# Node phase on the tensor engine: loop variables of the paired bias and product matmuls renamed in `nodes_pe`

A Trainium2 kernel in raw Bass, reviewed for correctness before it was run.

## The reference

~~~python
import numpy as np
import jax
import jax.numpy as jnp
def _softmax(x, axis=-1):
    return jax.nn.softmax(x, axis=axis)
def _gelu(x):
    return jax.nn.gelu(x, approximate=True)
def _silu(x):
    return jax.nn.silu(x)
def _sigmoid(x):
    return jax.nn.sigmoid(x)
def _layernorm(x, axis=-1, eps=1e-05):
    m = jnp.mean(x, axis=axis, keepdims=True)
    v = jnp.var(x, axis=axis, keepdims=True)
    return (x - m) / jnp.sqrt(v + eps)
def _scatter_add(tgt, idx, src, axis=0):
    return tgt.at[idx].add(src)
def _segment_sum(src, seg, n):
    return jax.ops.segment_sum(src, seg, n)
kernel_name = 'mk_gnn_resnorm_d4_gnn_r64_58393f'
def setup_inputs(seed: int=0):
    np.random.seed(seed)
    _w = jnp.asarray
    def _rec_inputs():
        import jax
        import jax.numpy as jnp
        _gk = jax.random.key(seed)
        x = -0.0005121 + 1.001 * jax.random.normal(jax.random.fold_in(_gk, 1), (100000, 64), jnp.float32)
        src = jax.random.randint(jax.random.fold_in(_gk, 2), (25000,), 0, 100000, jnp.int32)
        dst = jnp.minimum((100000 * jax.random.uniform(jax.random.fold_in(_gk, 3), (25000,)) ** 2.0).astype(jnp.int32), 99999)
        _o = jnp.argsort(dst, stable=True)
        src = src[_o]
        dst = dst[_o]
        edge_attr_64 = 4.59472e-05 + 1.00006 * jax.random.normal(jax.random.fold_in(_gk, 12), (25000, 64), jnp.float32)
        return (x, src, dst, edge_attr_64)
    x, src, dst, edge_attr_64 = _rec_inputs()
    def _L0_gnn_setup():
        import jax, jax.numpy as jnp
        import numpy as np
        N_NODES = 50000
        N_EDGES = 12500
        HID = 64
        ALPHA = 0.5
        EPS = 0.1
        key = jax.random.key(seed)
        k1, k2, k3, k4 = jax.random.split(key, 4)
        h = jax.random.normal(k1, (N_NODES, HID), dtype=jnp.float32)
        gate_w = jax.random.normal(k2, (2 * HID, 1), dtype=jnp.float32) * 0.05
        gate_b = jnp.zeros((1,), dtype=jnp.float32)
        src = jax.random.randint(k3, (N_EDGES,), 0, N_NODES, dtype=jnp.int64 if jax.config.jax_enable_x64 else jnp.int32)
        dst = jax.random.randint(k4, (N_EDGES,), 0, N_NODES, dtype=jnp.int64 if jax.config.jax_enable_x64 else jnp.int32)
        return {'h': h, 'gate_w': gate_w, 'gate_b': gate_b, 'src': src, 'dst': dst}
    _L0_gnn_all = _L0_gnn_setup()
    _L0_gnn_in = {k: v for k, v in _L0_gnn_all.items() if k in ('gate_w', 'gate_b')}
    del _L0_gnn_all
    def _L1_gnn_setup():
        import jax, jax.numpy as jnp
        import numpy as np
        N_NODES = 50000
        N_EDGES = 12500
        def gat_layer(x, src, dst, W, a_s, a_d, b, concat):
            N = x.shape[0]
            H, C = a_s.shape
            h = (x @ W).reshape(N, H, C)
            alpha_s = jnp.einsum('nhc,hc->nh', h, a_s)
            alpha_d = jnp.einsum('nhc,hc->nh', h, a_d)
            logits = jax.nn.leaky_relu(alpha_s[src] + alpha_d[dst], 0.2)
            m = jax.ops.segment_max(logits, dst, num_segments=N)
            e = jnp.exp(logits - m[dst])
            s = jax.ops.segment_sum(e, dst, num_segments=N)
            a = e / s[dst]
            out = jax.ops.segment_sum(h[src] * a[:, :, None], dst, num_segments=N)
            out = out.reshape(N, H * C) if concat else out.mean(axis=1)
            return out + b
        key = jax.random.key(seed)
        ks = jax.random.split(key, 10)
        in_c, hid, heads, out_c = (64, 64, 2, 64)
        x = jax.random.normal(ks[0], (N_NODES, in_c), dtype=jnp.float32)
        edge_index = jax.random.randint(ks[1], (2, N_EDGES), 0, N_NODES, dtype=jnp.int64)
        sc = lambda f: 1.0 / np.sqrt(f)
        W1 = jax.random.normal(ks[2], (in_c, heads * hid), dtype=jnp.float32) * sc(in_c)
        as1 = jax.random.normal(ks[3], (heads, hid), dtype=jnp.float32) * sc(hid)
        ad1 = jax.random.normal(ks[4], (heads, hid), dtype=jnp.float32) * sc(hid)
        b1 = jnp.zeros((heads * hid,), dtype=jnp.float32)
        W2 = jax.random.normal(ks[5], (heads * hid, heads * out_c), dtype=jnp.float32) * sc(heads * hid)
        as2 = jax.random.normal(ks[6], (heads, out_c), dtype=jnp.float32) * sc(out_c)
        ad2 = jax.random.normal(ks[7], (heads, out_c), dtype=jnp.float32) * sc(out_c)
        b2 = jnp.zeros((out_c,), dtype=jnp.float32)
        return {'x': x, 'edge_index': edge_index, 'W1': W1, 'as1': as1, 'ad1': ad1, 'b1': b1, 'W2': W2, 'as2': as2, 'ad2': ad2, 'b2': b2}
    _L1_gnn_all = _L1_gnn_setup()
    _L1_gnn_in = {k: v for k, v in _L1_gnn_all.items() if k in ('W1', 'as1', 'ad1', 'b1', 'W2', 'as2', 'ad2', 'b2')}
    del _L1_gnn_all
    def _L2_gnn_setup():
        import jax, jax.numpy as jnp
        import numpy as np
        N_NODES = 50000
        N_EDGES = 12500
        FEAT_DIM = 64
        key = jax.random.key(seed)
        k1, k2, k3 = jax.random.split(key, 3)
        x = jax.random.normal(k1, (N_NODES, FEAT_DIM), dtype=jnp.float32)
        beta = jnp.ones((1,), dtype=jnp.float32)
        row_index = jnp.sort(jax.random.randint(k2, (N_EDGES,), 0, N_NODES, dtype=jnp.int32))
        col_index = jax.random.randint(k3, (N_EDGES,), 0, N_NODES, dtype=jnp.int32)
        return {'x': x, 'beta': beta, 'row_index': row_index, 'col_index': col_index}
    _L2_gnn_all = _L2_gnn_setup()
    _L2_gnn_in = {k: v for k, v in _L2_gnn_all.items() if k in ('beta',)}
    del _L2_gnn_all
    def _L3_gnn_setup():
        import jax, jax.numpy as jnp
        import numpy as np
        N_NODES = 100000
        N_EDGES = 1250000
        D = 64
        key = jax.random.key(seed)
        ks = jax.random.split(key, 8)
        x = jax.random.normal(ks[0], (N_NODES, D), dtype=jnp.float32)
        edge_index = jax.random.randint(ks[1], (2, N_EDGES), 0, N_NODES, dtype=jnp.int64)
        edge_attr = jax.random.normal(ks[2], (N_EDGES, D), dtype=jnp.float32)
        s = 1.0 / np.sqrt(D)
        Wl = jax.random.uniform(ks[3], (D, D), jnp.float32, -s, s)
        bl = jax.random.uniform(ks[4], (D,), jnp.float32, -s, s)
        Wn = jax.random.uniform(ks[5], (D, D), jnp.float32, -s, s)
        bn = jax.random.uniform(ks[6], (D,), jnp.float32, -s, s)
        return {'x': x, 'edge_index': edge_index, 'edge_attr': edge_attr, 'Wl': Wl, 'bl': bl, 'Wn': Wn, 'bn': bn}
    _L3_gnn_all = _L3_gnn_setup()
    _L3_gnn_in = {k: v for k, v in _L3_gnn_all.items() if k in ('Wl', 'bl', 'Wn', 'bn')}
    del _L3_gnn_all
    return {'x': x, 'src': src, 'dst': dst, 'edge_attr_64': edge_attr_64, 'L0_gnn_gate_w': _L0_gnn_in['gate_w'], 'L0_gnn_gate_b': _L0_gnn_in['gate_b'], 'L1_gnn_W1': _L1_gnn_in['W1'], 'L1_gnn_as1': _L1_gnn_in['as1'], 'L1_gnn_ad1': _L1_gnn_in['ad1'], 'L1_gnn_b1': _L1_gnn_in['b1'], 'L1_gnn_W2': _L1_gnn_in['W2'], 'L1_gnn_as2': _L1_gnn_in['as2'], 'L1_gnn_ad2': _L1_gnn_in['ad2'], 'L1_gnn_b2': _L1_gnn_in['b2'], 'L2_gnn_beta': _L2_gnn_in['beta'], 'L3_gnn_Wl': _L3_gnn_in['Wl'], 'L3_gnn_bl': _L3_gnn_in['bl'], 'L3_gnn_Wn': _L3_gnn_in['Wn'], 'L3_gnn_bn': _L3_gnn_in['bn']}
def reference(x, src, dst, edge_attr_64, L0_gnn_gate_w, L0_gnn_gate_b, L1_gnn_W1, L1_gnn_as1, L1_gnn_ad1, L1_gnn_b1, L1_gnn_W2, L1_gnn_as2, L1_gnn_ad2, L1_gnn_b2, L2_gnn_beta, L3_gnn_Wl, L3_gnn_bl, L3_gnn_Wn, L3_gnn_bn):
    import jax
    import jax.numpy as jnp
    def _L0_gnn_ref(h, gate_w, gate_b, src, dst):
        import jax, jax.numpy as jnp
        import numpy as np
        N_NODES = 50000
        N_EDGES = 12500
        HID = 64
        ALPHA = 0.5
        EPS = 0.1
        n_nodes = h.shape[0]
        n_edges = src.shape[0]
        deg = jax.ops.segment_sum(jnp.ones((n_edges,), h.dtype), dst, num_segments=n_nodes)
        norm = jnp.clip(deg, 1.0, None) ** (-0.5)
        b_node = jnp.zeros((n_nodes,), h.dtype)
        w_dst = gate_w[:h.shape[1], 0]
        w_src = gate_w[h.shape[1]:, 0]
        g = jnp.tanh(h[dst] @ w_dst + h[src] @ w_src + gate_b[0])
        e = g * (norm[dst] * norm[src] * ALPHA + (EPS - ALPHA) * b_node[dst] * b_node[src])
        z = jax.ops.segment_sum(h[src] * e[:, None], dst, num_segments=n_nodes)
        return z
    def _L1_gnn_ref(x, edge_index, W1, as1, ad1, b1, W2, as2, ad2, b2):
        import jax, jax.numpy as jnp
        import numpy as np
        N_NODES = 50000
        N_EDGES = 12500
        def gat_layer(x, src, dst, W, a_s, a_d, b, concat):
            N = x.shape[0]
            H, C = a_s.shape
            h = (x @ W).reshape(N, H, C)
            alpha_s = jnp.einsum('nhc,hc->nh', h, a_s)
            alpha_d = jnp.einsum('nhc,hc->nh', h, a_d)
            logits = jax.nn.leaky_relu(alpha_s[src] + alpha_d[dst], 0.2)
            m = jax.ops.segment_max(logits, dst, num_segments=N)
            e = jnp.exp(logits - m[dst])
            s = jax.ops.segment_sum(e, dst, num_segments=N)
            a = e / s[dst]
            out = jax.ops.segment_sum(h[src] * a[:, :, None], dst, num_segments=N)
            out = out.reshape(N, H * C) if concat else out.mean(axis=1)
            return out + b
        N = x.shape[0]
        loops = jnp.arange(N, dtype=edge_index.dtype)
        src = jnp.concatenate([edge_index[0], loops])
        dst = jnp.concatenate([edge_index[1], loops])
        h = gat_layer(x, src, dst, W1, as1, ad1, b1, concat=True)
        out = gat_layer(h, src, dst, W2, as2, ad2, b2, concat=False)
        return out
    def _L2_gnn_ref(x, beta, row_index, col_index):
        import jax, jax.numpy as jnp
        import numpy as np
        N_NODES = 50000
        N_EDGES = 12500
        FEAT_DIM = 64
        N = x.shape[0]
        eps = 1e-08
        xn = x * jax.lax.rsqrt(jnp.sum(x * x, axis=-1, keepdims=True) + eps)
        att = beta[0] * jnp.sum(xn[row_index] * xn[col_index], axis=-1)
        m = jax.ops.segment_max(att, row_index, num_segments=N)
        m = jnp.where(jnp.isfinite(m), m, 0.0)
        e = jnp.exp(att - m[row_index])
        denom = jax.ops.segment_sum(e, row_index, num_segments=N)
        alpha = e / jnp.maximum(denom[row_index], 1e-16)
        out = jax.ops.segment_sum(alpha[:, None] * x[col_index], row_index, num_segments=N)
        return out
    def _L3_gnn_ref(x, edge_index, edge_attr, Wl, bl, Wn, bn):
        import jax, jax.numpy as jnp
        import numpy as np
        N_NODES = 100000
        N_EDGES = 1250000
        D = 64
        src = edge_index[0]
        dst = edge_index[1]
        e_proj = edge_attr @ Wl + bl
        msg = jax.nn.relu(x[src] + e_proj)
        agg = jax.ops.segment_sum(msg, dst, num_segments=x.shape[0])
        return (x + agg) @ Wn + bn
    edge_index = jnp.stack([src, dst])
    x = _layernorm(x + _L0_gnn_ref(x, L0_gnn_gate_w, L0_gnn_gate_b, src, dst), axis=-1)
    x = _layernorm(x + _L1_gnn_ref(x, edge_index, L1_gnn_W1, L1_gnn_as1, L1_gnn_ad1, L1_gnn_b1, L1_gnn_W2, L1_gnn_as2, L1_gnn_ad2, L1_gnn_b2), axis=-1)
    x = _layernorm(x + _L2_gnn_ref(x, L2_gnn_beta, src, dst), axis=-1)
    x = _layernorm(x + _L3_gnn_ref(x, edge_index, edge_attr_64, L3_gnn_Wl, L3_gnn_bl, L3_gnn_Wn, L3_gnn_bn), axis=-1)
    return x
_drawn_inputs = setup_inputs
def setup_inputs(seed=0):
    import zlib
    import numpy as np
    out = dict(_drawn_inputs(seed))
    spreads = {'L1_gnn_b1': (0.0, 0.1), 'L1_gnn_b2': (0.0, 0.1)}
    factors = {'L1_gnn_ad1': 3.495, 'L1_gnn_ad2': 11.552, 'L3_gnn_bl': 5.354}
    for name, (base, spread) in spreads.items():
        noise = np.random.default_rng([zlib.crc32(name.encode()), seed]).standard_normal(out[name].shape)
        drawn = base * np.exp(spread * noise) if base else spread * noise
        out[name] = jnp.asarray(drawn.astype(out[name].dtype))
    for name, factor in factors.items():
        out[name] = (out[name] * factor).astype(out[name].dtype)
    return out
~~~

## The kernel before

This version deadlocked:

~~~text
DeadlockException: Deadlock detected!
simulate(): machine quiescent with 17 timeline(s) still parked — deadlock:
  core 0 I-2464: parked on SemWait { wait: SyncWait { sync_type: semaphore, id: 198, ant_name: Some("s_gate_stored0"), wait_mode: sem_ge_imm, wait_value: Some(416), wait_reg: None }, receive_overhead_ns: 8 }
  core 0 I-2675: parked on SemWait { wait: SyncWait { sync_type: semaphore, id: 123, ant_name: Some("s_node_terms"), wait_mode: sem_ge_imm, wait_value: Some(200), wait_reg: None }, receive_overhead_ns: 0 }
  core 0 I-3156: parked on SemWait { wait: SyncWait { sync_type: semaphore, id: 113, ant_name: Some("s_node_squares2"), wait_mode: sem_ge_imm, wait_value: Some(200), wait_reg: None }, receive_overhead_ns: 7 }
  core 0 I-3158: parked on DeviceAcquire { device: Engine { engine: DVE, component: WAIT_STAGE }, role: OTHER, parts: DeviceParts { mask: 65535, mode: 0 } }
  core 0 I-3161: parked on DeviceAcquire { device: Engine { engine: DVE, component: WAIT_STAGE }, role: OTHER, parts: DeviceParts { mask: 65535, mode: 0 } }
  core 0 I-4411: parked on SemWait { wait: SyncWait { sync_type: semaphore, id: 122, ant_name: Some("s_node_product"), wait_mode: sem_ge_imm, wait_value: Some(199), wait_reg: None }, receive_overhead_ns: 8 }
  core 0 I-4412: parked on DeviceAcquire { device: Engine { engine: Activation, component: WAIT_STAGE }, role: OTHER, parts: DeviceParts { mask: 65535, mode: 0 } }
[cut]
~~~

Parts that the change does not touch are left out, as marked.

~~~python
from contextlib import ExitStack
import concourse.bass as bass
from concourse import mybir
F32 = mybir.dt.float32
I32 = mybir.dt.int32
BF16 = mybir.dt.bfloat16
ALU = mybir.AluOpType
ACT = mybir.ActivationFunctionType
AX = mybir.AxisListType.X
NODES, EDGES, D, H = 100000, 25000, 64, 2
P = 125
NJ = NODES // P
ROWS = EDGES + NODES
J = EDGES // P
NC = 8
SPLIT = 112
ROWS_DONE = 2 * 16
PALL = 128
U = 2
EPS = 1e-5
START = (20, 40)
GROUPS = (0, 4, 9, 14, 19, 23, 25)
W1ROW, W2ROW = D + 5, 2 * D + 4
NW = W2ROW + 4 + D
SORT = 32768
LOW_BITS, SKIP_AT, SKIP, BASE, PAD_KEY = 15, 64768, 768, 256, 129600
assert EDGES <= 1 << LOW_BITS and ROWS <= PAD_KEY
FAR = 1 << 20
SCANS_BETWEEN = 2
FPS = 16
LOW = -1e38
# ... lines 32 to 55 left out
def skewed_by_two(eng, pairs_n, body):
    body(0, 0, True, False)
    for i in range(1, 4):
        body(i, i % 2, True, True)
    with eng.Fori(2, pairs_n // 2) as k:
        for q in range(2):
            body(2 * k + q, q, True, True)
    body(pairs_n, 0, False, True)
def skewed3(eng, pairs_n, body, chain=None):
    body(0, True, False, False)
    body(1, True, True, False)
    before = chain.n if chain else 0
    body(2, True, True, True)
    per = chain.n - before if chain else 0
    with eng.Fori(3, pairs_n) as i:
        if chain:
            total = chain.n
            chain.base, chain.n = (i - 3) * per + total, 0
        body(i, True, True, True)
        if chain:
            assert chain.n == per
    if chain:
        chain.base, chain.n = 0, total + (pairs_n - 3) * per
    body(pairs_n, False, True, True)
    body(pairs_n + 1, False, False, True)
def build(nc, x, src, dst, edge_attr, gate_w, gate_b, W1, as1, ad1, b1, W2, as2, ad2, b2, beta, Wl, bl, Wn, bn, out):
    ctx = ExitStack()
    with ctx:
        def sb(name, shape, dt=F32):
            return ctx.enter_context(nc.sbuf_tensor(name, shape, dt))
        def sem(name):
            return ctx.enter_context(nc.semaphore(name))
# ... lines 88 to 98 left out
        wa = sb("wa", [128, 4])
        node_w = sb("node_w", [128, NW])
        out_w = sb("out_w", [D, D])
        wn_pair = sb("wn_pair", [128, 128])
# ... lines 103 to 105 left out
        ones3 = sb("ones3", [3, 128], BF16)
        bias_parts = [sb(f"bias_parts{n}", [1, 3, w], BF16) for n, w in enumerate((D, D, NW))]
        node_bias = sb("node_bias", [128, 2 * NW], BF16)
        ones_pair = sb("ones_pair", [128, P], BF16)
        piece = sb("bias_part", [1, NW], BF16)
        rest = sb("bias_rest", [1, NW])
        wa_pair = sb("wa_pair", [128, 8])
        att1 = sb("att1", [128, 4, D])
# ... lines 114 to 116 left out
        wl_diag = sb("wl_diag", [128, 128])
        bias_row = sb("bias_row", [1, NW])
        r_x1 = [sb(f"r_x1{u}", [P, NC, W1ROW]) for u in range(U)]
        both_x_t = sb("x_t", [128, U * NC * P])
        x_t = [both_x_t[:, u * NC // 2 * P:(u + 1) * NC // 2 * P] for u in range(U)]
        row_mean = sb("row_mean", [128, 1])
        b1_col = sb("b1_col", [128, 1])
# ... lines 124 to 130 left out
        banks = ctx.enter_context(nc.psum_tensor("banks", [128, 8, 512], F32))
# ... lines 132 to 135 left out
        X1 = nc.dram_tensor("x1_rows", [ROWS, W1ROW], F32).ap()
        H2 = nc.dram_tensor("h2_rows", [ROWS, W2ROW], F32).ap()
        X2 = nc.dram_tensor("x2_rows", [ROWS, D], F32).ap()
        X3 = nc.dram_tensor("x3_rows", [ROWS, D], F32).ap()
        NORM = nc.dram_tensor("norm_rows", [NODES, 2], F32).ap()
        PLACES = nc.dram_tensor("edge_places", [2, EDGES], I32).ap()
        ED = nc.dram_tensor("x1_mixed_edge_rows", [EDGES, 2 * D], F32).ap()
        EP = nc.dram_tensor("edge_projections", [EDGES, D], F32).ap()
        SORTED = nc.dram_tensor("sorted_pairs", [2, SORT], I32).ap()
# ... lines 145 to 149 left out
        A = sb("edge_rows", [PALL, J * (W1ROW + D)])
# ... lines 151 to 184 left out
        def scatter(g, table, frm, idx, cols, done):
            for j in range(cols):
                g.indirect_dma_start(out=table, out_offset=bass.IndirectOffsetOnAxis(ap=idx[:, j:j + 1], axis=0),
                                     in_=frm[:, j, :] if len(frm.shape) == 3 else frm[:, j:j + 1], in_offset=None,
                                     bounds_check=last_row(g, table.shape[0]), oob_is_err=False).then_inc(done, 16)
        ALL = 16 * J
        s_ends, s_gx = sems("s_ends s_gx")
# ... lines 192 to 206 left out
        with nc.Block() as block:
            @block.sync
            def _(sp):
# ... lines 210 to 219 left out
                sp.wait_ge(s_made, 2)
                sp.dma_start(node_w[D:2 * D, :], node_w[0:D, :]).then_inc(s_wd, 16)
                for h in range(2):
                    for k in range(3):
                        sp.dma_start(node_bias[h * D + k:h * D + k + 1, :].rearrange("o (c f) -> o c f", f=NW),
                                     bias_parts[2][:, k].unsqueeze(1).to_broadcast([1, 2, NW])).then_inc(s_wd, 16)
                for h in range(2):
                    half = slice(h * D, h * D + D)
# ... lines 228 to 243 left out
            def _(dve):
# ... lines 245 to 250 left out
                dve.memset(dst_place_i_all, 0)
                dve.memset(ones_pair[:, :], 1.0)
                for t in (node_bias, w1_t_diag, wl_diag, wa_pair, wn_pair):
                    dve.memset(t[:, :], 0.0)
                dve.memset(wn_diag[:, :], 0.0).then_inc(s_made, 1)
# ... lines 256 to 281 left out
                dve.wait_ge(s_mixp, 2)
                y_cols = slice(W2ROW + 4, NW)
                v.link(dve.tensor_copy(heads_w[:, :], bank[3][:, 0:W2ROW]))
                v.link(dve.tensor_copy(node_w[0:D, 0:W2ROW], bank[1][0:D, 0:W2ROW]))
                v.link(dve.tensor_copy(node_w[0:D, W2ROW:W2ROW + 4], wa[0:D, :]))
                v.link(dve.tensor_tensor(node_w[0:D, y_cols], bank[1][0:D, W2ROW:W2ROW + D], ident[0:D, 0:D], ALU.add))
                centre(D, node_w[0:D, y_cols])
                v.link(dve.tensor_tensor(out_w[0:D, :], out_w[0:D, :], ident[0:D, 0:D], ALU.add))
                centre(D, out_w[0:D, :])
# ... lines 291 to 298 left out
                v.link(dve.memset(ones3[:, :], 1.0))
                for row, to, w in ((bn_row, bias_parts[0], D), (bl_row, bias_parts[1], D), (bias_row, bias_parts[2], NW)):
                    v.link(dve.tensor_copy(rest[:, 0:w], row[:, 0:w]))
                    for k in range(3):
# ... lines 303 to 309 left out
            def _(pe):
# ... lines 311 to 313 left out
                pe.wait_ge(s_w1sb, 1)
                pe.matmul(bank[3][:, 0:W2ROW], w1_t_diag[:, :], w2_ext[:, :], start=True, stop=True)
                for rows, w in ((bank[1][0:D, :], w1_t[:, :]), (bank[2][0:1, :], b1_col[:, :])):
                    pe.matmul(rows[:, 0:W2ROW], w, w2_ext[:, :], start=True, stop=True)
                    done = pe.matmul(rows[:, W2ROW:W2ROW + D], w, w2_mean[:, :], start=True, stop=True)
                done.then_inc(s_mixp, 1)
        def rowbuf(name, width, n=U):
            return [sb(f"{name}{u}", [P, NC, width]) for u in range(n)]
        def rowbuf_all(name, width):
            pair = [sb(f"{name}{u}", [PALL, NC, width]) for u in range(U)]
            return pair, [t[0:P] for t in pair]
        n_in, n_c, n_sq = rowbuf("n_in", D), rowbuf("n_c", D), rowbuf("n_sq", D)
        n_out_all, n_out = rowbuf_all("n_out", D)
        r_h2 = rowbuf("r_h2", W2ROW)
        r_x2_all, r_x2 = rowbuf_all("r_x2", D)
        r_x3, r_x3_all = r_x2, r_x2_all
        n_t = [sb(f"n_t{u}", [128, NC // 2 * P]) for u in range(U)]
        o1_t = sb("o1_t", [128, 4 * SORT // 128])
        n_mean, n_var, n_sd, n_r = ([sb(f"n_{n}{u}", [P, NC]) for u in range(U)] for n in ("mean", "var", "sd", "r"))
        n_var2, n_sd2, n_r2 = ([sb(f"n_{n}{u}", [P, NC]) for u in range(U)] for n in ("var2", "sd2", "r2"))
        e_dup = [sb(f"e_dup{u}", [P, NC, 2, D]) for u in range(U)]
        NCH = NJ // NC
        def phase(name, names, double=""):
            made = {n: sem(f"s_{name}_{n}") for n in names.split()}
            made.update({n: [sem(f"s_{name}_{n}{u}") for u in range(U)] for n in double.split()})
            return type(name, (), made)
        def flat(t):
            return t.rearrange("p c f -> p (c f)")
        def wide(t, width=D):
            return t.unsqueeze(2).to_broadcast([P, t.shape[1], width])
        def cols3(t):
            return t.rearrange("p (c f) -> p c f", f=D)
        def is_first(i):
            return isinstance(i, int) and i == 0
        def is_at(i, n):
            return isinstance(i, int) and i == n
        def h2_slot(c):
            return bank[4 + c // 3][0:P, c % 3 * W2ROW:c % 3 * W2ROW + W2ROW]
        def rows_dma(sp, to, frm, done):
            for part in (slice(0, SPLIT), slice(SPLIT, P)):
                sp.dma_start(to[part, :], frm[part, :]).then_inc(done, 16)
        def node_rows(t, i, u, width):
            return t.rearrange("(p j) f -> p (j f)", p=P)[:, bass.ds((2 * i + u) * NC * width, NC * width)]
        def transposed_rows(pe, rows, u):
            for c in range(NC // 2):
                done = pe.transpose(bank[4 + u][:, c * P:(c + 1) * P], flat(rows[:, 2 * c:2 * c + 2, :]), ident[0:P, 0:P])
            return done
        def transposed_act(u):
            return nc.scalar.copy(x_t[u], bank[4 + u][:, 0:NC // 2 * P])
        def add_bias(pe, to, bias):
            pe.matmul(to, ones3[:, 0:P], bias, start=True, stop=False)
        sn = phase("node", "centred squares squares2 var var2 dev dev2 x1 turned turned_sb x1_rows product terms row x2", "loaded x1_out h2_out x2_out")
        product = [banks[0:P, 2 * h:2 * h + 2, 0:2 * NW].rearrange("p b (c w) -> p b c w", w=NW) for h in range(2)]
        NPAIRS = NCH // 2
        def half(t, h):
            return t[:, h * NC // 2:(h + 1) * NC // 2, :].rearrange("p (c b) w -> p b c w", b=2)
        def nodes_sp(sp):
            def load(i, u):
                rows_dma(sp, flat(n_in[u][:, :, :]), node_rows(x, i, u, D), sn.loaded[u])
            def store(i):
                for u in range(U):
                    sp.wait_ge(sn.terms, 4 * i + 2 * u + 2)
                    rows_dma(sp, node_rows(X1[EDGES:ROWS], i, u, W1ROW), flat(r_x1[u][:, :, :]), sn.x1_out[u])
                    sp.wait_ge(sn.row, 4 * i + 2 * u + 2)
                    rows_dma(sp, node_rows(H2[EDGES:ROWS], i, u, W2ROW), flat(r_h2[u][:, :, :]), sn.h2_out[u])
            def store_x2(i):
                for u in range(U):
                    sp.wait_ge(sn.x2, 2 * i + u + 1)
                    rows_dma(sp, node_rows(X2[EDGES:ROWS], i, u, D), flat(r_x2[u][:, :, :]), sn.x2_out[u])
            def load_next(i):
                for u in range(U):
                    sp.wait_ge(sn.centred, 2 * i + u + 1)
                    load(i + 1, u)
            for u in range(U):
                load(0, u)
            load_next(0)
            load_next(1)
            with nc.sync.Fori(2, NPAIRS - 1) as i:
                store(i - 2)
                load_next(i)
                store_x2(i - 2)
            for i in range(NPAIRS - 3, NPAIRS):
                store(i)
                store_x2(i)
            for u in range(U):
                for s in (sn.x1_out, sn.h2_out, sn.x2_out):
                    sp.wait_ge(s[u], ROWS_DONE * NPAIRS)
        def nodes_dve(dve):
            def body(i, a, b, c):
                j, k = i - 1, i - 2
                if b:
                    for u in range(U):
                        dve.wait_ge(sn.squares, 2 * j + u + 1)
                        dve.tensor_reduce(n_var[u][:, :], n_sq[u][:, :, :], AX, ALU.add).then_inc(sn.var, 1)
                if c:
                    for u in range(U):
                        if not is_at(i, 2):
                            dve.wait_ge(sn.x1_out[u], ROWS_DONE * k)
                        dve.tensor_copy(r_x1[u][:, :, 0:D], x1_in[u][:, :, 0:D]).then_inc(sn.x1_rows, 1)
                if b:
                    for u in range(U):
                        dve.wait_ge(sn.dev, 2 * j + u + 1)
                        v.link(dve.reciprocal(n_r[u][:, :], n_sd[u][:, :]))
                        if not is_at(i, 1):
                            dve.wait_ge(sn.turned, 2 * j - 1 + u)
                            dve.wait_ge(sn.x1_rows, 2 * j - 1 + u)
                        dve.tensor_tensor(x1_in[u][:, :, 0:D], n_c[u][:, :, :], wide(n_r[u][:, :]), ALU.mult).then_inc(sn.x1, 1)
                if a:
                    for u in range(U):
                        dve.wait_ge(sn.loaded[u], ROWS_DONE * i + ROWS_DONE)
                        v.link(dve.tensor_reduce(n_mean[u][:, :], n_in[u][:, :, :], AX, ALU.add))
                        v.link(dve.tensor_scalar(n_mean[u][:, :], n_mean[u][:, :], -1.0 / D, None, ALU.mult))
                        dve.tensor_tensor(n_c[u][:, :, :], n_in[u][:, :, :], wide(n_mean[u][:, :]), ALU.add).then_inc(sn.centred, 1)
                if c:
                    for u in range(U):
                        dve.wait_ge(sn.squares2, 4 * k + 2 * u + 2)
                        dve.tensor_reduce(n_var2[u][:, :], n_out[u][:, :, :], AX, ALU.add).then_inc(sn.var2, 1)
                    for u in range(U):
                        dve.wait_ge(sn.dev2, 2 * k + u + 1)
                        v.link(dve.reciprocal(n_r2[u][:, :], n_sd2[u][:, :]))
                        if not is_at(i, 2):
                            dve.wait_ge(sn.x2_out[u], ROWS_DONE * k)
                        dve.wait_ge(sn.row, 4 * k + 2 * u + 2)
                        dve.tensor_tensor(r_x2[u][:, :, :], e_dup[u][:, :, 0, :], wide(n_r2[u][:, :]), ALU.mult).then_inc(sn.x2, 1)
            skewed3(nc.vector, NPAIRS, body, v)
        def nodes_act(act):
            def body(i, a, b, c):
                j, k = i - 1, i - 2
                if b:
                    for u in range(U):
                        act.wait_ge(sn.var, 2 * j + u + 1)
                        nc.scalar.activation(n_sd[u][:, :], n_var[u][:, :], ACT.Sqrt, bias=eps[0:P, :]).then_inc(sn.dev, 1)
                for u in range(U):
                    if c:
                        act.wait_ge(sn.x1_rows, 2 * k + u + 1)
                        for h in range(2):
                            act.wait_ge(sn.product, 4 * k + 2 * u + h + 1)
                            y = product[h][:, :, :, W2ROW + 4:NW]
                            nc.scalar.copy(half(r_x1[u][:, :, D + 1:W1ROW], h), product[h][:, :, :, W2ROW:W2ROW + 4]).then_inc(sn.terms, 1)
                            nc.scalar.activation(half(n_out[u][:, :, :], h), y, ACT.Square, scale=D ** -0.5).then_inc(sn.squares2, 1)
                            if h == 0 and not is_at(i, 2):
                                act.wait_ge(sn.x2, 2 * k - 1 + u)
                                act.wait_ge(sn.h2_out[u], ROWS_DONE * k)
                            nc.scalar.copy(half(e_dup[u][:, :, 0, :], h), y)
                            nc.scalar.copy(half(r_h2[u][:, :, :], h), product[h][:, :, :, 0:W2ROW]).then_inc(sn.row, 1)
                    if b:
                        act.wait_ge(sn.turned, 2 * j + u + 1)
                        transposed_act(u).then_inc(sn.turned_sb, 1)
                if a:
                    for u in range(U):
                        act.wait_ge(sn.centred, 2 * i + u + 1)
                        nc.scalar.activation(flat(n_sq[u][:, :, :]), flat(n_c[u][:, :, :]), ACT.Square, scale=D ** -0.5).then_inc(sn.squares, 1)
                if c:
                    for u in range(U):
                        act.wait_ge(sn.var2, 2 * k + u + 1)
                        nc.scalar.activation(n_sd2[u][:, :], n_var2[u][:, :], ACT.Sqrt, bias=eps[0:P, :]).then_inc(sn.dev2, 1)
            skewed3(nc.scalar, NPAIRS, body)
        def nodes_pe(pe):
            def body(i, a, b, c):
                j, k = i - 1, i - 2
                for u in range(U):
                    if c:
                        pe.wait_ge(sn.turned_sb, 2 * k + u + 1)
                        for h in range(2):
                            if u or not is_at(i, 2):
                                pe.wait_ge(sn.row, 4 * k - 1 + 2 * u + h)
                            for b in range(2):
                                pe.matmul(bank[2 * h + b][0:P, 0:2 * NW], ones_pair[b * D:b * D + D, :], node_bias[b * D:b * D + D, :], start=True, stop=False)
                            for n in range(2):
                                at = (2 * h + n) * P
                                for b in range(2):
                                    rows = slice(b * D, b * D + D)
                                    done = pe.matmul(product[h][:, b, n, :], x_t[u][rows, at:at + P], node_w[rows, :], start=False, stop=n == 1)
                            done.then_inc(sn.product, 1)
                    if b:
                        pe.wait_ge(sn.x1, 2 * j + u + 1)
                        transposed_rows(pe, x1_in[u], u).then_inc(sn.turned, 1)
            skewed3(nc.tensor, NPAIRS, body)
        assert ROWS // P // NC % 2
        sx3 = phase("x3", "squares var dev x3", "loaded stored")
        X3CH = ROWS // P // NC
        def x3_sp(sp):
            def load(i, u):
                rows_dma(sp, flat(r_x2[u][:, :, :]), node_rows(X2, i, u, D), sx3.loaded[u])
            def store(i, u):
                rows_dma(sp, node_rows(X3, i, u, D), flat(n_out[u][:, :, :]), sx3.stored[u])
            for u in range(U):
                load(0, u)
            with nc.sync.Fori(1, X3CH // 2) as i:
                for u in range(U):
                    sp.wait_ge(sx3.x3, 2 * i - 1 + u)
                    load(i, u)
                    store(i - 1, u)
            for u in range(U):
                sp.wait_ge(sx3.x3, X3CH - 2 + u)
                if u < X3CH % 2:
                    load(X3CH // 2, u)
                store(X3CH // 2 - 1, u)
            sp.wait_ge(sx3.x3, X3CH)
            store(X3CH // 2, 0)
        def x3_stored(eng):
            for u in range(U):
                eng.wait_ge(sx3.stored[u], ROWS_DONE * ((X3CH + 1 - u) // 2))
        def x3_dve(dve):
            def body(i, us):
                for u in us:
                    dve.wait_ge(sx3.squares, turn(i, 1, 0, u, us))
                    dve.tensor_reduce(n_var[u][:, :], n_sq[u][:, :, :], AX, ALU.add).then_inc(sx3.var, 1)
                for u in us:
                    dve.wait_ge(sx3.dev, turn(i, 1, 0, u, us))
                    v.link(dve.reciprocal(n_r[u][:, :], n_sd[u][:, :]))
                    if not is_first(i):
                        dve.wait_ge(sx3.stored[u], ROWS_DONE * i)
                    dve.tensor_tensor(n_out[u][:, :, :], r_x2[u][:, :, :], wide(n_r[u][:, :]), ALU.mult).then_inc(sx3.x3, 1)
            pairs(nc.vector, X3CH, body, v)
        def x3_act(act):
            def body(i, us):
                for u in us:
                    act.wait_ge(sx3.loaded[u], ROWS_DONE * i + ROWS_DONE)
                    nc.scalar.activation(flat(n_sq[u][:, :, :]), flat(r_x2[u][:, :, :]), ACT.Square, scale=D ** -0.5).then_inc(sx3.squares, 1)
                for u in us:
                    act.wait_ge(sx3.var, turn(i, 1, 0, u, us))
                    nc.scalar.activation(n_sd[u][:, :], n_var[u][:, :], ACT.Sqrt, bias=eps[0:P, :]).then_inc(sx3.dev, 1)
            pairs(nc.scalar, X3CH, body)
        so = phase("out", "turned turned_sb y squares copied var dev row", "loaded0 loaded1 stored0 stored1")
        so_loaded, so_stored = (so.loaded0, so.loaded1), (so.stored0, so.stored1)
        o_in, o_out = (n_c, n_in), (n_out, r_x2)
        assert NPAIRS % 2 == 0
        def out_load(sp, i, q):
            for u in range(U):
                if not is_first(i) and not is_at(i, 1):
                    sp.wait_ge(so.turned, 2 * i - 3 + u)
                rows_dma(sp, flat(o_in[q][u][:, :, :]), node_rows(X3[EDGES:ROWS], i, u, D), so_loaded[q][u])
        def out_store(sp, i, q):
            for u in range(U):
                sp.wait_ge(so.row, 2 * i + u + 1)
                rows_dma(sp, node_rows(out, i, u, D), flat(o_out[q][u][:, :, :]), so_stored[q][u])
        def out_sp(sp, start, end):
            with nc.sync.Fori(start // 2, end // 2) as k:
                for q in range(2):
                    out_load(sp, 2 * k + q, q)
                    out_store(sp, 2 * k + q - 3, 1 - q)
        def out_stored(eng):
            for q in range(2):
                for u in range(U):
                    eng.wait_ge(so_stored[q][u], ROWS_DONE * NPAIRS // 2)
        def y_bank(q, u):
            return bank[1 + 2 * q + u][0:P, :]
        def out_pe(pe):
            def body(i, q, a, b):
                if b:
                    for u in range(U):
                        pe.wait_ge(so.turned_sb, 2 * i - 1 + u)
                        if not is_at(i, 1) and not is_at(i, 2):
                            pe.wait_ge(so.copied, 2 * i - 5 + u)
                        add_bias(pe, y_bank(1 - q, u), wn_bias[:, :])
                        for c in range(NC // 2):
                            done = pe.matmul(y_bank(1 - q, u)[:, c * 128:(c + 1) * 128], n_t[u][:, c * P:(c + 1) * P], wn_pair[:, :],
                                             start=False, stop=c == NC // 2 - 1)
                        done.then_inc(so.y, 1)
                if a:
                    for u in range(U):
                        pe.wait_ge(so_loaded[q][u], ROWS_DONE // 2 * (i - q) + ROWS_DONE)
                        for c in range(NC // 2):
                            done = pe.transpose(bank[5 + u][:, c * P:(c + 1) * P], flat(o_in[q][u][:, 2 * c:2 * c + 2, :]), ident[0:P, 0:P])
                        done.then_inc(so.turned, 1)
            skewed_by_two(nc.tensor, NPAIRS, body)
        def out_act(act):
            def body(i, q, a, b):
                if b:
                    for u in range(U):
                        act.wait_ge(so.y, 2 * i - 1 + u)
                        nc.scalar.activation(flat(n_sq[u][:, :, :]), y_bank(1 - q, u), ACT.Square, scale=D ** -0.5).then_inc(so.squares, 1)
                        if not is_at(i, 1) and not is_at(i, 2):
                            act.wait_ge(so.row, 2 * i - 5 + u)
                        nc.scalar.copy(e_dup[u][:, :, 1 - q, :], cols3(y_bank(1 - q, u))).then_inc(so.copied, 1)
                if a:
                    for u in range(U):
                        act.wait_ge(so.turned, 2 * i + u + 1)
                        nc.scalar.copy(n_t[u][:, :], bank[5 + u][:, 0:NC // 2 * P]).then_inc(so.turned_sb, 1)
                if b:
                    for u in range(U):
                        act.wait_ge(so.var, 2 * i - 1 + u)
                        nc.scalar.activation(n_sd[u][:, :], n_var[u][:, :], ACT.Sqrt, bias=eps[0:P, :]).then_inc(so.dev, 1)
            skewed_by_two(nc.scalar, NPAIRS, body)
        def out_dve(dve, start, end):
            def body(k, q, first):
                at = 4 * k + 2 * q + 1
                for u in range(U):
                    dve.wait_ge(so.squares, at + u)
                    dve.tensor_reduce(n_var[u][:, :], n_sq[u][:, :, :], AX, ALU.add).then_inc(so.var, 1)
                for u in range(U):
                    dve.wait_ge(so.dev, at + u)
                    v.link(dve.reciprocal(n_r[u][:, :], n_sd[u][:, :]))
                    if not first:
                        dve.wait_ge(so_stored[q][u], ROWS_DONE * k)
                    dve.wait_ge(so.copied, at + u)
                    dve.tensor_tensor(o_out[q][u][:, :, :], e_dup[u][:, :, q, :], wide(n_r[u][:, :]), ALU.mult).then_inc(so.row, 1)
            if start == 0:
                for q in range(2):
                    body(0, q, True)
            first, links = max(start // 2, 1), v.n
            with nc.vector.Fori(first, end // 2) as k:
                v.base, v.n = (k - first) * 2 * U + links, 0
                for q in range(2):
                    body(k, q, False)
            v.base, v.n = 0, links + (end // 2 - first) * 2 * U
        prev_i, next_i = plane("prev_i", I32), plane("next_i", I32)
        cont, last, more = plane("cont"), plane("last"), plane("more")
        reach_f, reach_r = plane("reach_f"), plane("reach_r")
        pen_f, pen_reach = plane("pen_f"), plane("pen_reach")
        heads = [plane(f"head{h}") for h in range(2)]
        both_tops = sb("tops", [PALL, 2 * J])
        tops = [both_tops[0:P, h * J:h * J + J] for h in range(2)]
        norm_place_src_all = both_tops[:, :].rearrange("p (j a) -> p j a", a=2)
        norm_place_src = norm_place_src_all[0:P, :, :]
        pass_f_t, pen_f_t, pass_r_t = (sb(n, [128, P]) for n in ("pass_f_t", "pen_f_t", "pass_r_t"))
        cross_in = sb("cross_in", [128, 128])
        crossed = sb("crossed", [128, P + 1])
        carry_in, ends = sb("carry_in", [P, 2]), sb("ends", [P, 2])
        carry_rows = [sb(f"carry_rows{h}", [P, D]) for h in range(2)]
        s_tin, s_tout = sems("s_tin s_tout")
        crossings = {"dve": 0, "pe": 0, "bank": bank[0]}
        first_end, pass_pen = plane("first_end"), sb("pass_pen", [P, 1])
        small = sb("small", [P, 40])
        first_i, first_scat_i = sb("first_i", [P, 1], I32), sb("first_scat_i", [P, 1], I32)
        ECH = J // NC
        def chunk(t, i, u):
            return t[:, bass.ds((2 * i + u) * NC, NC)] if len(t.shape) == 2 else t[:, bass.ds((2 * i + u) * NC, NC), :]
        def tall(row):
            return row[:, :].unsqueeze(1).to_broadcast([P, NC, D])
        def dots_dve(dve, products, chunks):
            start = v.n
# ... lines 647 to 733 left out
        SW = NC + 1
# ... lines 735 to 750 left out
        SF, SLOT_BITS = SORT // 128, SORT.bit_length() - 1
        F_BITS = SF.bit_length() - 1
# ... lines 753 to 758 left out
        FULL = EDGES // SF
# ... lines 760 to 769 left out
        STEPS = list(sort_steps())
        CUTS = [0, STEPS.index(("direct", F_BITS + 1)), STEPS.index(("direct", F_BITS + 4)), len(STEPS)]
        PARTS = list(zip(CUTS, CUTS[1:]))
# ... lines 773 to 844 left out
        ORDER_DONE = (5 * 16, (5 + 6) * 16, (5 + 6 + 5) * 16)
# ... lines 846 to 937 left out
        def transpose_pairs(pe, frm, to):
            for c in range(NC // 2):
                done = pe.transpose(to[:, c * P:(c + 1) * P], flat(frm[:, 2 * c:2 * c + 2, :]), ident[0:P, 0:P])
            return done
        def product_pairs(pe, u, w, to, alone=True):
            for c in range(NC // 2):
                done = pe.matmul(to[0:P, c * 128:(c + 1) * 128], n_t[u][:, c * P:(c + 1) * P], w[:, :], start=alone, stop=alone or c == NC // 2 - 1)
# ... lines 945 to 979 left out
        def project_pe(pe):
            def product(i):
                u = i % 2
                pe.wait_ge(sp_.turned_sb, i + 1)
# ... lines 984 to 986 left out
                for c in range(NC // 2):
                    done = pe.matmul(bank[6 + u][0:P, c * 128:(c + 1) * 128], p_t[u][:, c * P:(c + 1) * P], wl_diag[:, :], start=False, stop=c == NC // 2 - 1)
                done.then_inc(sp_.y, 1)
            for i in range(ECH):
# ... lines 991 to 997 left out
                if i:
                    product(i - 1)
            product(ECH - 1)
        def project_act(act):
            def row(i):
# ... lines 1003 to 1027 left out
        with nc.Block() as block:
            @block.gpsimd
            def _(g):
# ... lines 1031 to 1040 left out
                g.indirect_dma_start(out=X1, out_offset=bass.IndirectOffsetOnAxis(ap=first_scat_i[:, :], axis=0), in_=first_x1, in_offset=None,
                                     bounds_check=last_row(g, ROWS), oob_is_err=False).then_inc(s_first, 16)
                g.wait_ge(s_first, 2 * 16)
            @block.sync
# ... lines 1045 to 1187 left out
            def _(pe):
                nodes_pe(pe)
                project_pe(pe)
                def products(i):
# ... lines 1192 to 1195 left out
                    for c in range(NC // 2):
                        done = pe.matmul(bank[2 + u][0:P, 8 * c:8 * c + 8], n_t[u][:, c * P:c * P + P], wa_pair[:, :], start=True, stop=True)
                    done.then_inc(s0.terms, 1)
                for i in range(ECH):
# ... lines 1200 to 1208 left out
                pe.wait_ge(s0.row, ECH)
                pe.matmul(bank[2][0:P, 0:8], n_t[1][:, 0:P], wa_pair[:, :], start=True, stop=True).then_inc(s0.terms, 1)
        crossings["bank"] = bank[0]
        s1 = phase("att1", "args exps repeated own x turned turned_sb h2 row", "loaded mixed stored")
        xa = rows_of(0, W1ROW)
        turned_pair = [[t[:, :] for t in n_t], [o1_t[:, b * (NC // 2 * P):(b + 1) * (NC // 2 * P)] for b in range(2)]]
        SHARE = 2 * J // 5
        GPSIMD_COLS, VECTOR_COLS = slice(0, SHARE), slice(SHARE, J)
# ... lines 1217 to 1219 left out
        GCOLS = NC * max(end - start for start, end in groups)
# ... lines 1221 to 1228 left out
        LAST = NC * (groups[-1][1] - groups[-1][0])
# ... lines 1230 to 1368 left out
        with nc.Block() as block:
            @block.gpsimd
            def _(g):
# ... lines 1372 to 1380 left out
                g.indirect_dma_start(out=H2, out_offset=bass.IndirectOffsetOnAxis(ap=first_scat_i[:, :], axis=0), in_=first_row, in_offset=None,
                                     bounds_check=last_row(g, ROWS), oob_is_err=False).then_inc(s_first, 16)
                g.wait_ge(s_first, 4 * 16)
            @block.vector
# ... lines 1385 to 1420 left out
            def _(pe):
# ... lines 1422 to 1431 left out
                def heads_chunk(i):
# ... lines 1433 to 1436 left out
                    for c in range(NC):
# ... lines 1438 to 1440 left out
                        done = pe.matmul(h2_slot(c), turned_pair[u][c // 4][:, c % 4 * P:c % 4 * P + P], heads_w[:, :],
                                         start=False, stop=c % 3 == 2 or c == NC - 1)
                    done.then_inc(s1.h2, 1)
                for start, end in groups:
# ... lines 1445 to 1455 left out
                add_bias(pe, bank[4][0:P, 0:W2ROW], h2_bias[:, 0:W2ROW])
                pe.matmul(bank[4][0:P, 0:W2ROW], turned_pair[0][0][:, 0:P], heads_w[:, :], start=False, stop=True).then_inc(s1.h2, 1)
            @block.scalar
            def _(act):
# ... lines 1460 to 1535 left out
        with nc.Block() as block:
            @block.gpsimd
            def _(g):
# ... lines 1539 to 1548 left out
                g.indirect_dma_start(out=X2, out_offset=bass.IndirectOffsetOnAxis(ap=first_scat_i[:, :], axis=0), in_=first_x2, in_offset=None,
                                     bounds_check=last_row(g, ROWS), oob_is_err=False).then_inc(s_first, 16)
                g.wait_ge(s_first, 8 * 16)
            @block.vector
# ... lines 1553 to 1771 left out
        OUT_CUTS = (8, 18, 28, 38, 44, 46)
# ... lines 1773 to 1869 left out
_INS = ['x', 'src', 'dst', 'edge_attr_64', 'L0_gnn_gate_w', 'L0_gnn_gate_b', 'L1_gnn_W1', 'L1_gnn_as1', 'L1_gnn_ad1', 'L1_gnn_b1', 'L1_gnn_W2', 'L1_gnn_as2', 'L1_gnn_ad2', 'L1_gnn_b2', 'L2_gnn_beta', 'L3_gnn_Wl', 'L3_gnn_bl', 'L3_gnn_Wn', 'L3_gnn_bn']
def kernel(**inputs):
# ... lines 1872 to 1874 left out
    from concourse.bass_utils import run_bass_kernel_spmd
    nc = bacc.Bacc("TRN2", target_bir_lowering=False, num_devices=1)
    arrays, args = {}, []
    for name in _INS:
        a = np.ascontiguousarray(inputs[name])
        arrays[f"in_{name}_dram"] = a
        args.append(nc.dram_tensor(f"in_{name}_dram", a.shape, mybir.dt.from_np(a.dtype), kind="ExternalInput").ap())
    out = nc.dram_tensor("out_dram", (100000, 64), mybir.dt.float32, kind="ExternalOutput").ap()
# ... lines 1883 to 1886 left out
~~~

## The change

The node phase multiplies two transposed 64-row chunks held one above the other in `x_t[u]` by weights stacked twice in `node_w`, and starts each PSUM bank with a bias matmul. The inner loops over the two chunks used the name `b`, which is also the parameter of `body` that switches the transpose stage on and off. Renaming the inner variable to `odd` keeps the stage flag intact, so the last drain trip no longer enters the transpose stage and waits for an `x1` that never comes.

~~~diff
--- before.py
+++ after.py
@@ -476,15 +476,15 @@
                         pe.wait_ge(sn.turned_sb, 2 * k + u + 1)
                         for h in range(2):
                             if u or not is_at(i, 2):
                                 pe.wait_ge(sn.row, 4 * k - 1 + 2 * u + h)
-                            for b in range(2):
-                                pe.matmul(bank[2 * h + b][0:P, 0:2 * NW], ones_pair[b * D:b * D + D, :], node_bias[b * D:b * D + D, :], start=True, stop=False)
+                            for odd in range(2):
+                                pe.matmul(bank[2 * h + odd][0:P, 0:2 * NW], ones_pair[odd * D:odd * D + D, :], node_bias[odd * D:odd * D + D, :], start=True, stop=False)
                             for n in range(2):
                                 at = (2 * h + n) * P
-                                for b in range(2):
+                                for odd in range(2):
                                     rows = slice(b * D, b * D + D)
-                                    done = pe.matmul(product[h][:, b, n, :], x_t[u][rows, at:at + P], node_w[rows, :], start=False, stop=n == 1)
+                                    done = pe.matmul(product[h][:, odd, n, :], x_t[u][rows, at:at + P], node_w[rows, :], start=False, stop=n == 1)
                             done.then_inc(sn.product, 1)
                     if b:
                         pe.wait_ge(sn.x1, 2 * j + u + 1)
                         transposed_rows(pe, x1_in[u], u).then_inc(sn.turned, 1)
~~~

## The check

The check is the build for the chip, then a run in the instruction-level simulator with its race detector on. The run must end, and the outputs must be finite and agree with the reference within bounds. The ways it can end:

A. it passes
B. a data race: two accesses to the same memory (SBUF, PSUM or DRAM) that nothing orders, a PSUM bank conflict among them
C. a semaphore race: a wait that different increments can meet, or an increment or clear that is not ordered with a wait and can change what the wait sees
D. deadlock or hang: instructions wait on each other for ever, whether the build finds the cycle, the simulator stops, or the run times out
E. NaN or inf turns up in an output or on the way
F. wrong values: finite, but they differ from the reference by more than the check allows
G. a read of memory that was never written or still holds another tile's data, or an access out of bounds
H. the build refuses the kernel: no space, an operand or instruction that the hardware rules do not allow, or a check of the builder such as low-precision accumulation
I. the chip stops the program with an error

## The review, before the run

**The old hang.** `NPAIRS` is 800/8/2 = 50. The last call is `body(pairs_n + 1, False, False, True)`. Before the change, `for b in range(2)` left `b` at 1. `if b:` then ran `pe.wait_ge(sn.x1, 2 * j + u + 1)` with j = 50, a wait for 101 when `sn.x1` ends at 100. The tensor engine stopped after u = 0 of that trip, which matches the activation engine parked on product >= 199. With `odd`, the flag stays False in that trip and the wait is not issued.

**Counts after the change.**
- `sn.product` gets 4 increments per trip over k = 0..49, so 200. The activation engine waits for at most 4·49+2+1+1 = 200. Safe.
- `sn.row` also reaches 200. The wait `4 * k - 1 + 2 * u + h` names the previous reader of the same bank pair: for k, u = 0, h = 0 it is 4k-1, the copy of (k-1, u = 1, h = 0). Safe.
- `sn.turned` and `sn.x1` both end at 100, and no later trip asks for more. Safe.
- `x_t[u]` is rewritten only after `sn.turned`. The tensor engine issues that transpose after its products on the same `x_t[u]`, in order. Safe.

**The doubtful place: `rows = slice(b * D, b * D + D)`.** This line stands inside `for odd in range(2)` and still says `b`. That name now means the stage flag of `body(i, a, b, c)`, so no NameError is raised.
- In trips i = 2..50, `b` is True and `rows` is `slice(64, 128)` for both `odd` values.
- In trip i = 51, `b` is False and `rows` is `slice(0, 64)` for both.

`transposed_rows` turns chunks 2c and 2c+1 together: chunk 2c lands on partitions 0:64 and chunk 2c+1 on 64:128. `half(t, h)` splits `(c b)` with b = 2, so `product[h][:, 0, n, :]` must hold the even chunk and `product[h][:, 1, n, :]` the odd one. Now `product[h][:, odd, n, :]` receives `x_t[u][64:128]` times `node_w[64:128]` for both. For k = 0..48, each even chunk gets its odd neighbour's result. In k = 49, each odd chunk gets the even one's.

Per partition that is 392 + 8 = 400 of 800 nodes, so 50,000 of 100,000 rows. The wrong product feeds the attention terms in `r_x1[..., D+1:]`, the H2 row, and `y`, which becomes `r_x2`. A node whose `y` belongs to another node gives a normalised row with errors of order one. No bound would accept that.

**Other suspicions.**
- Uninitialised reads: both halves of `x_t` are written by `transposed_act`. `node_w[D:2 * D, :]` is filled by DMA from `node_w[0:D, :]`. Nothing unwritten is read.
- Bounds and shapes: 64 rows on each operand, same start partition, 2·NW = 400 fp32 columns per bank. Legal.
- Accumulation: one bias with `start=True` per bank covers both `n` column ranges, and the products follow with `start=False`. The order is unchanged.
- PSUM conflict: bank 2h now takes its bias from rows 0:64 and its products from rows 64:128. The Trainium skill's PSUM page says writes of different row tiles into one bank can collide when simultaneous. Between the two stands the bias of bank 2h+1 on rows 64:128, equally long, so the product starts after the first bias has streamed. In the last trip, the product into bank 2h+1 is held behind a product on rows 0:64. A strict checker leaves a small risk.
- NaN: the wrong rows are real node results, so the square roots and exponentials stay finite.
- The later blocks were not reached before the hang, so a little risk remains there.

The place that deserves the least trust is the `rows` line.

Chances: A 2%, B 5%, C 1%, D 3%, E 1%, F 86%, G 1%, H 1%, I 0%.

Forecast: F.

## The result

The version failed with a data race.

~~~text
PsumBankConflict: PSUM bank conflict (core 0): PE WRITE(banks) and the earlier PE WRITE(banks) both use PSUM bank 0, partitions 0-31, and nothing orders them: the earlier instruction is PE instruction #21 and engine PE is only synchronized with PE instructions through #16. PSUM collision: two Tensor Engine matmuls from different row tiles (stationary operands at SBUF partitions 0 and 64, tiling mode 64x128) write the same PSUM bank quadrant (partitions 0-124 and 0-124) without ordering. The PE array runs different row tiles of one tiling mode concurrently; on trn2 this is NRT error 1004 (PSUM_COLLISION) at 4 or more fp32 columns per matmul and silently wrong sums at 1-2 columns. Order the two with a semaphore wait, or put them on different banks. (neuron-cc's scheduler fences such pairs, in a pass concourse does not run; Tile serializes the accesses to each PSUM bank.)
Prior Instruction I-4929 :  PE Matmult wait:S[s_node_turned_sb]>=1 out=[dt.float32@banks_set:[[4096, 125], [1, 400]]] in=[dt.bfloat16@node_bias_set:[[400, 64], [1, 400]], dt.bfloat16@ones_pair_set:[[125, 64], [1, 125]]] start_tensor_calc=True stop_tensor_calc=False tile_size=(64, 128) tile_position=(0, 0) 
Current Instruction I-4931 :  PE Matmult out=[dt.float32@banks_set:[[4096, 125], [1, 200]]] in=[dt.float32@node_w_set+12800:[[200, 64], [1, 200]], dt.float32@x_t_set+128000:[[2000, 64], [1, 125]]] start_tensor_calc=False stop_tensor_calc=False tile_size=(64, 128) tile_position=(64, 0) 
~~~

## The repair

A later version passed the same check. Against the failing version:

~~~diff
--- before.py
+++ after.py
@@ -476,19 +476,19 @@
                         pe.wait_ge(sn.turned_sb, 2 * k + u + 1)
                         for h in range(2):
                             if u or not is_at(i, 2):
                                 pe.wait_ge(sn.row, 4 * k - 1 + 2 * u + h)
                             for odd in range(2):
                                 pe.matmul(bank[2 * h + odd][0:P, 0:2 * NW], ones_pair[odd * D:odd * D + D, :], node_bias[odd * D:odd * D + D, :], start=True, stop=False)
                             for n in range(2):
                                 at = (2 * h + n) * P
                                 for odd in range(2):
-                                    rows = slice(b * D, b * D + D)
+                                    rows = slice(odd * D, odd * D + D)
                                     done = pe.matmul(product[h][:, odd, n, :], x_t[u][rows, at:at + P], node_w[rows, :], start=False, stop=n == 1)
                             done.then_inc(sn.product, 1)
                     if b:
                         pe.wait_ge(sn.x1, 2 * j + u + 1)
                         transposed_rows(pe, x1_in[u], u).then_inc(sn.turned, 1)
             skewed3(nc.tensor, NPAIRS, body)
         assert ROWS // P // NC % 2
         sx3 = phase("x3", "squares var dev x3", "loaded stored")
         X3CH = ROWS // P // NC
~~~

## Why

The cause is one line that the rename left behind. In `for odd in range(2)` the operand rows are still `rows = slice(b * D, b * D + D)`. Before the change `b` was the inner loop variable. After it, `b` is the parameter of `body(i, a, b, c)` that switches the transpose stage.

`skewed3` first calls `body` with `c` set in `body(2, True, True, True)`. There `b` is True, so `rows` is `slice(64, 128)` for both values of `odd`. For i = 2, k = 0, u = 0, h = 0 the tensor engine issues:

1. The bias for bank 0 from `ones_pair[0:64]` and `node_bias[0:64]`, 400 columns. This is I-4929 in the message: the wait is `s_node_turned_sb` >= 1, which is 2·0+0+1, and the tile position is (0, 0).
2. The bias for bank 1 from rows 64:128.
3. The product n = 0, odd = 0 into `product[0][:, 0, 0, :]`, which is bank 0, from `x_t[0][64:128]` and `node_w[64:128]`. This is I-4931 at tile position (64, 0). Its offsets fit: `node_w_set+12800` is 64·200 and `x_t_set+128000` is 64·2000.

Instructions 1 and 3 write the same quadrants of bank 0 from different row tiles of the 64x128 tiling. There is no semaphore wait between them, and `pe.wait_ge(sn.row, ...)` is skipped for this u and i. The tool does not take program order on one engine as ordering across row tiles. It says so: "The PE array runs different row tiles of one tiling mode concurrently". The run therefore stops at the first product of the phase.

In the deadlocked version the inner `b` took 0 and 1, so in `nodes_pe` bank 2h used only rows 0:64 and bank 2h+1 only rows 64:128. Its printed hang has the activation engine waiting for `s_node_product` >= 199 out of 200, so nearly all trips had run without this stop.

The repair is one line, `rows = slice(odd * D, odd * D + D)`. It restores one row tile per bank, so bias and products of a bank share a row tile. Reuse of a bank in later trips is still guarded by `sn.row`. The rename to `odd` that cured the hang is unchanged.

The repair is a cure, since it also fixes the data. By the code, in trips i = 2 to 50 the even chunk of each pair would have received the odd chunk's product, and in trip i = 51 the odd chunk would have received the even one's. A run that went past the conflict would have given finite but wrong rows. That consequence was not run; the repaired version passed the whole check, values included.

The evidence does not settle whether instructions 1 and 3 would overlap in time on hardware. The bias for bank 1 stands between them on the same row tile as instruction 3.

## On a chip

Yes: by the code, half the node rows would get their neighbour chunk's product, so the result would be wrong whatever the timing. The Trainium skill's page on PSUM also says that two tensor-engine writes from different row tiles into one bank and quadrant at the same time raise error 1004 at four or more columns, and these write 400 and 200. Whether these two really overlap in time is shown by nothing above.

## The review in hindsight

The review found the right line, gave the wrong rows trip by trip, and even named the two writes that the tool reports, but chose F where the result is B.

The step that went wrong is "Between the two stands the bias of bank 2h+1 on rows 64:128, equally long, so the product starts after the first bias has streamed." It used an estimate of duration in place of an ordering. The class being tested is an access pair that nothing orders, and the review itself had stated the rule on row tiles. The code shows that no wait stands between the bias `pe.matmul(bank[2 * h + odd]...` at rows 0:64 and the product at rows 64:128.

It also did not weigh which symptom comes first. The conflict exists at the first product of trip i = 2, whereas wrong values are only seen when the outputs are compared after the whole run. The review put 5% on B; with the cause in hand, B deserved the larger share.

## What to carry to other kernels

When a loop variable is renamed because it shadows an outer name, search the loop body for every remaining use of the old name: the outer name keeps it valid, so no error is raised. Where matmuls use half of the array, check that all writes of one tiling mode to the same PSUM bank quadrant come from the same row tile, or that a semaphore wait that covers the earlier matmul, or an explicit drain, stands between them; between different row tiles of one tiling mode on one bank quadrant, program order and estimated durations do not satisfy the race detector. When one line causes both a conflict that the race detector reports and wrong values, the conflict stops the simulated run first, because in this check outputs are compared only at the end.
